# A change to a kernel

A Trainium2 kernel in raw Bass. Each change is traced through the code before it is run; then its result is given, and at the end why.

## The inputs

The reference program's inputs, by name, type and shape:

~~~text
x: float32 [32, 256, 256]
ctx_1024: float32 [32, 256, 256]
L0_xattn_Wq: float32 [256, 256]
L0_xattn_Wk: float32 [256, 256]
L0_xattn_Wv: float32 [256, 256]
L1_xattn_norm1_w: float32 [256]
L1_xattn_norm1_b: float32 [256]
L1_xattn_norm2_w: float32 [256]
L1_xattn_norm2_b: float32 [256]
L1_xattn_norm3_w: float32 [256]
L1_xattn_norm3_b: float32 [256]
L1_xattn_gamma1: float32 [256]
L1_xattn_gamma2: float32 [256]
L1_xattn_fc1_w: float32 [4, 256]
L1_xattn_fc1_b: float32 [4]
L1_xattn_fc2_w: float32 [256, 4]
L1_xattn_fc2_b: float32 [256]
~~~

## The kernel

This version passes the check below. Parts that the changes do not touch are left out, as marked.

~~~python
from contextlib import ExitStack
import concourse.bass as bass
from concourse import mybir
F32 = mybir.dt.float32
BF16 = mybir.dt.bfloat16
I32 = mybir.dt.int32
ALU = mybir.AluOpType
ACT = mybir.ActivationFunctionType
AX = mybir.AxisListType
P = 128
B = 32
N = 256
D = 256
NT = N // P
DC = D // P
TILES = B * NT
NH = 16
DK = D // NH
H = 4
U = H + 2
EPS = 1e-5
VW = 32
# ... lines 23 to 29 stand in the diff
SLOT = 64
SU = 6 * U
CO = 2 * H + 2
SC = 6 * CO
HP = [(8 * o + 2 * i + e, 8 * o + 2 * i + e + 2) for o in range(2) for e in range(2) for i in (0, 2)]
# ... lines 35 to 37 left out
for _name, _w in (("w1", 2), ("b1", 2), ("w2", 2), ("b2", 2), ("w3", 2), ("b3", 2), ("g1", 2), ("g2", 2),
                  ("even", 1), ("odd", 1), ("fc1b", H), ("a5", DC * (H + 1)), ("fc1", DC * H)):
# ... lines 40 to 42 left out
def build(nc, x, ctx, x0t, c0t, wqt, wkt, wvt, params, out):
    stack = ExitStack()
    def sb(name, shape, dt=F32):
        return stack.enter_context(nc.sbuf_tensor(name, shape, dt))
    def sem(name):
        return stack.enter_context(nc.semaphore(name))
    psum = stack.enter_context(nc.psum_tensor("psum", [P, 8 * 512], F32))
    bank = [psum[:, 512 * i:512 * (i + 1)] for i in range(8)]
    def tiles(ap, w=256):
        return ap[:, 0:2 * w].rearrange("p (a b) -> p a b", a=2)
    par = sb("par", [P, NPAR])
    ident = sb("ident", [P, P])
    identb = sb("identb", [P, P], BF16)
    sel = sb("sel", [2 * VW, NT * P], BF16)
    meanw = sb("meanw", [P, P])
    scalew = sb("scalew", [P, P])
    x0T, c0T = sb("x0T", [P, DC, N]), sb("c0T", [P, DC, N])
    wqT, wkT, wvT = (sb(n, [P, DC, D]) for n in ("wqT", "wkT", "wvT"))
    qT = sb("qT", [P, 2, N])
    kTm = sb("kTm", [P, 2, 2, N])
    v1 = sb("v1", [P, NT, NH, VW])
# ... lines 64 to 83 stand in the diff
    prodQ = sb("prodQ", [P, DC, (H + 1) ** 2])
    prodK = sb("prodK", [P, DC, U * U])
    Q = sb("Q", [P, (H + 1) ** 2])
    K = sb("K", [P, U * U])
    rA = sb("rA", [P, TILES])
    hpre = sb("hpre", [P, TILES, H])
    ha = sb("ha", [P, TILES, H + 1])
    W5 = sb("W5", [P, TILES, H + 1])
# ... lines 92 to 96 left out
    w1s, b1s = sb("w1s", [P, DC]), sb("b1s", [P, DC])
    fc1s = sb("fc1s", [P, DC, H])
    g12 = sb("g12", [P, DC])
    cut = sb("cut", [P, TILES, CO])
# ... lines 101 to 103 left out
    co = sb("co", [P, TILES, CO])
    Rt = sb("Rt", [P, DC, CO])
    Rcut = sb("Rcut", [P, DC, CO])
    stR = sb("stR", [P, DC, 2, SLOT], BF16)
    RT = sb("RT", [P, DC * P], BF16)
# ... lines 109 to 121 stand in the diff
    par_in, q_in, k_in, v_in = sem("par_in"), sem("q_in"), sem("k_in"), sem("v_in")
    consts = sem("consts")
    q_mm, k_mm, v_mm = sem("q_mm"), sem("k_mm"), sem("v_mm")
    qT_ok, kT_ok, v1_ok = sem("qT_ok"), sem("kT_ok"), sem("v1_ok")
    s0_mm, max0_ok, exp0_ok = sem("s0_mm"), sem("max0_ok"), sem("exp0_ok")
    p0_mm, o0_mm = sem("p0_mm"), sem("o0_mm")
    oT_ok = [sem("oT_first"), sem("oT_second")]
# ... lines 129 to 142 stand in the diff
    st_mm, right_ok = sem("st_mm"), sem("right_ok")
    sT_ok = [sem("sT_even"), sem("sT_odd")]
    s2_mm, max2_ok, m_mm, m_ok, s2m_mm = sem("s2_mm"), sem("max2_ok"), sem("m_mm"), sem("m_ok"), sem("s2m_mm")
    exp2_ok, o2_mm, o2_saved = sem("exp2_ok"), sem("o2_mm"), sem("o2_saved")
    o2T_ok, back_mm = sem("o2T_ok"), sem("back_mm")
    ct_mm, cT_ok, f_mm, fin_ok = sem("ct_mm"), sem("cT_ok"), sem("f_mm"), sem("fin_ok")
    out_done = sem("out_done")
# ... lines 150 to 168 stand in the diff
        return to[:, :, 0:6 * w].rearrange("p t (s k) -> p t s k", k=w)[:, :, a:a + step * (n - 1) + 1:step, :]
# ... lines 170 to 176 stand in the diff
    def couple(v, q, t, half):
        first = 8 * q + 4 * t + 2 * half
        return v[:, first:first + 2, :].rearrange("p m r -> p (m r)")
    block = stack.enter_context(nc.Block())
    @block.sync
    def _(sp):
        sp.dma_start(par[:, :], params).then_inc(par_in, 16)
# ... lines 184 to 207 stand in the diff
        count = [0]
        def link(ins, name=None):
            ins.then_inc(alg, 1)
            count[0] += 1
            dve.wait_ge(alg, count[0])
            if name:
                ALG[name] = count[0]
        def left_cuts(v, left, to, w):
            link(dve.tensor_copy(slots(to, w, SLOTS_L[0]), repeated(v, 3)))
            link(dve.tensor_tensor(left, v, to[:, :, 0:w], ALU.subtract))
            link(dve.tensor_copy(slots(to, w, SLOTS_L[1]), repeated(left, 2)))
            link(dve.tensor_tensor(to[:, :, 5 * w:6 * w], left, to[:, :, 3 * w:4 * w], ALU.subtract))
# ... lines 220 to 226 left out
        a5 = c_("a5").rearrange("p (c k) -> p c k", c=DC)
        link(dve.tensor_scalar(w1s[:, :], c_("w1"), SCALE1, None, ALU.mult))
        link(dve.tensor_scalar(b1s[:, :], c_("b1"), SCALE1, None, ALU.mult))
        link(dve.tensor_scalar(fc1s[:, :, :], c_("fc1").rearrange("p (c k) -> p c k", c=DC), 1.0 / SCALE1, None,
                               ALU.mult), "scaled")
# ... lines 232 to 234 left out
        for c in range(DC):
            link(dve.tensor_scalar(MT[:, c, 0:H + 1], a5c[:, c, :], c_("w3", c), None, ALU.mult))
            link(dve.tensor_copy(MT[:, c, U - 1:U], c_("b3", c)))
        for dst, src, n in ((prodQ, a5c, H + 1), (prodK, MT, U)):
            for c in range(DC):
                link(dve.tensor_tensor(dst[:, c, :].rearrange("p (i j) -> p i j", i=n),
                                       src[:, c, :].unsqueeze(2).to_broadcast([P, n, n]),
                                       src[:, c, :].unsqueeze(1).to_broadcast([P, n, n]), ALU.mult), "prods")
        dve.wait_ge(k_mm, 1)
        for e, m in enumerate(("even", "odd")):
            dve.tensor_scalar(kTm[:, e, :, :], tiles(bank[1]), c_(m), None, ALU.mult).then_inc(kT_ok, 1)
# ... lines 246 to 251 stand in the diff
                if p >= 2:
                    dve.wait_ge(exp0_ok, 4 * (p - 1))
# ... lines 254 to 259 stand in the diff
                    dve.wait_ge(o0_mm, p - 1)
                dve.tensor_copy(PT[:, 1, :], bank[6][:, :]).then_inc(pt0_ok[1], 1)
        dve.wait_ge(o0_mm, NHP)
        dve.tensor_copy(oT[:, 1, :], bank[1][:, :]).then_inc(oT_ok[1], 1)
        dve.wait_ge(ot_mm, 1)
        for t in range(NT):
            o = bank[5 + t][:, :].rearrange("p (h k) -> p h k", h=NH)
            dve.reciprocal(hsum[:, t, :].unsqueeze(2), o[:, :, DK:DK + 1]).then_inc(hsum_ok, 1)
        for t in range(NT):
            o = bank[5 + t][:, :].rearrange("p (h k) -> p h k", h=NH)
            dve.wait_ge(hsum_ok, t + 1)
            dve.tensor_tensor(tgt2[:, t, :].rearrange("p (h k) -> p h k", h=NH), o[:, :, 0:DK],
                              hsum[:, t, :].unsqueeze(2).to_broadcast([P, NH, DK]), ALU.mult).then_inc(tgt2_ok, 1)
        def rsqrt(v, y, t, chain):
            chain(dve.tensor_scalar(y.bitcast(I32), v.bitcast(I32), 1, None, ALU.logical_shift_right))
            chain(dve.tensor_scalar(y.bitcast(I32), y.bitcast(I32), -1.0, RSQRT_SEED, ALU.mult, ALU.add))
            for _ in range(NEWTON):
# ... lines 277 to 343 stand in the diff
            w = big[:, 0:TILES * n * n].rearrange("p (t j i) -> p t j i", t=TILES, j=n)
            link(dve.tensor_tensor(w, v.unsqueeze(2).to_broadcast([P, TILES, n, n]),
# ... lines 346 to 352 stand in the diff
        link(dve.tensor_tensor(hpre[:, :, :], oa[:, :, 0:H], spread(rA[:, :], H), ALU.mult))
        link(dve.tensor_tensor(hpre[:, :, :], hpre[:, :, :], c_("fc1b").unsqueeze(1).to_broadcast([P, TILES, H]),
                               ALU.add), "hpre")
        dve.wait_ge(gelu_ok, 1)
        quadratic(W5[:, :, :], ha[:, :, :], Q[:, :], H + 1)
        link(dve.tensor_tensor(W5[:, :, :], W5[:, :, :], ha[:, :, :], ALU.mult))
        link(dve.tensor_reduce(var[:, :], W5[:, :, :], AX.X, ALU.add))
        link(dve.tensor_scalar(var[:, :], var[:, :], EPS, None, ALU.add))
        rsqrt(var[:, :], r3[:, :], t3[:, :], link)
        link(dve.tensor_tensor(ut[:, :, 0:H + 1], ha[:, :, :], spread(r3[:, :], H + 1), ALU.mult), "u")
        quadratic(uK[:, :, :], ut, K[:, :], U)
        dve.wait_ge(zero_ok, 8)
        left_cuts(uK[:, :, :], cut[:, :, 0:U], sU[:, 0, :, :], U)
        ALG["left"] = count[0]
        def maxima(p):
# ... lines 368 to 370 left out
            dve.tensor_reduce(nm2[:, p % 2, :, 0:NT], scored(p).rearrange("p (m t k) -> p m t k", m=2, t=NT), AX.X,
                              ALU.max, negate=True).then_inc(max2_ok, 1)
        def turned(p):
            dve.wait_ge(st_mm, p + 1)
            if p >= 2:
                dve.wait_ge(s2_mm, p - 1)
            dve.tensor_copy(sT[:, 1, :], bank[6][:, 0:NT * P].bitcast(BF16)).then_inc(sT_ok[1], 1)
        def collected(q):
# ... lines 379 to 381 left out
            dve.tensor_copy(o2T[:, q % 2, :], bank[7][:, 0:N]).then_inc(o2T_ok, 1)
        def returned(q):
            dve.wait_ge(back_mm, q + 1)
            dve.tensor_copy(OB[:, 8 * q:8 * (q + 1), :],
                            bank[7][:, N:N + NT * P].rearrange("p (t k) -> p t k", k=VW)[:, :, 0:U]).then_inc(o2_saved, 1)
        turned(1)
        for p in range(PAIRS + 3):
# ... lines 389 to 392 left out
            if p < PAIRS:
                maxima(p)
            if p % 2 == 0 and 2 <= p < PAIRS - 1:
                turned(p + 1)
        returned(QUADS - 1)
        dve.wait_ge(o2_saved, QUADS)
        ob = OB[:, :, :]
        link(dve.reciprocal(rB[:, :].unsqueeze(2), ob[:, :, U - 1:U]))
        link(dve.tensor_tensor(co[:, :, H:CO - 1], ob[:, :, 0:H + 1], spread(rB[:, :], H + 1), ALU.mult))
# ... lines 402 to 411 stand in the diff
    def _(pool):
        pool.memset(ident[:, :], 0.0).then_inc(consts, 1)
        pool.memset(identb[:, :], 0.0).then_inc(consts, 1)
        pool.memset(sel[:, :], 0.0).then_inc(consts, 1)
        pool.wait_ge(consts, 3)
        pool.affine_select(out=ident[:, :], in_=ident[:, :], compare_op=ALU.not_equal, fill=1.0, base=0,
                           pattern=[[-1, P]], channel_multiplier=1).then_inc(consts, 1)
        pool.affine_select(out=identb[:, :], in_=identb[:, :], compare_op=ALU.not_equal, fill=1.0, base=0,
                           pattern=[[-1, P]], channel_multiplier=1).then_inc(consts, 1)
        for m in range(2):
            if m == 1:
# ... lines 423 to 432 stand in the diff
        pool.memset(co[:, :, CO - 1:CO], 1.0).then_inc(zero_ok, 1)
        pool.memset(stR[:, :, :, :], 0.0).then_inc(zero_ok, 1)
        pool.memset(nm2[:, :, :, :], 0.0).then_inc(zero_ok, 1)
# ... lines 436 to 463 stand in the diff
        def rlink(ins):
            ins.then_inc(right_ok, 1)
        rlink(pool.tensor_copy(slots(to, U, SLOTS_R[0]), repeated(u[:, :, :], 2)))
        rlink(pool.tensor_copy(to[:, :, 5 * U:6 * U], u[:, :, :]))
        pool.wait_ge(right_ok, 2)
        rlink(pool.tensor_tensor(cutR[:, :, :], u[:, :, :], to[:, :, 0:U], ALU.subtract))
        pool.wait_ge(right_ok, 3)
        rlink(pool.tensor_copy(slots(to, U, SLOTS_R[1]), repeated(cutR[:, :, :], 2)))
        pool.wait_ge(right_ok, 4)
        rlink(pool.tensor_tensor(to[:, :, 2 * U:3 * U], cutR[:, :, :], to[:, :, U:2 * U], ALU.subtract))
    @block.scalar
    def _(act):
# ... lines 476 to 482 stand in the diff
        for p in range(NHP + 1):
            if p == 6:
                act.wait_ge(o0_mm, NHP // 2)
                act.activation(oT[:, 0, :], bank[0][:, :], ACT.Copy).then_inc(oT_ok[0], 1)
            if p < NHP:
                for m in range(2):
# ... lines 489 to 492 left out
                    for t in range(NT):
                        act.activation(EH(n)[:, t * N:(t + 1) * N], SBANK[p % 2][m][:, t * N:(t + 1) * N], ACT.Exp,
                                       bias=hmax[:, n, t:t + 1]).then_inc(exp0_ok, 1)
            if p >= 1:
                act.wait_ge(p0_mm, 2 * p - 1)
# ... lines 498 to 531 stand in the diff
        act.activation(ha[:, :, 0:H], hpre[:, :, :], ACT.Gelu).then_inc(gelu_ok, 1)
        def turned(p):
            act.wait_ge(st_mm, p + 1)
            if p >= 2:
                act.wait_ge(s2_mm, p - 1)
            act.activation(sT[:, 0, :], bank[6][:, 0:NT * P].bitcast(BF16), ACT.Copy).then_inc(sT_ok[0], 1)
        def maxima_turned(p):
# ... lines 539 to 541 left out
            act.activation(nm2T[:, p % 2, :], bank[6][0:2 * VW, NT * P:NT * P + P // 2].bitcast(BF16), ACT.Copy).then_inc(m_ok, 1)
        def weights(p):
# ... lines 544 to 546 left out
            act.activation(PT2[:, p % 4, :, :].rearrange("p m n -> p (m n)"),
                           scored(p), ACT.Exp).then_inc(exp2_ok, 1)
# ... lines 549 to 557 left out
        for p in range(PAIRS):
# ... lines 559 to 561 left out
            act.activation(cT[:, p % 2, :], bank[4 + p % 2][:, 0:NT * P // 2].bitcast(BF16), ACT.Copy).then_inc(cT_ok, 1)
    @block.tensor
    def _(pe):
        pe.wait_ge(par_in, 16)
        pe.wait_ge(consts, 9)
        a5 = c_("a5").rearrange("p (c k) -> p c k", c=DC)
# ... lines 568 to 570 left out
        for arrived, n, w, src, b, done in ((q_in, 32, wqT, x0T, 0, q_mm), (k_in, 32, wkT, c0T, 1, k_mm)):
            pe.wait_ge(arrived, n)
# ... lines 573 to 576 left out
            last.then_inc(done, 1)
        pe.wait_ge(v_in, 16)
        for t in range(NT):
            for c in range(DC):
                last = pe.matmul(bank[2][:, t * D:(t + 1) * D], c0T[:, c, t * P:(t + 1) * P], wvT[:, c, :],
                                 start=c == 0, stop=c == DC - 1)
        last.then_inc(v_mm, 1)
        pe.wait_ge(alg, ALG["prods"])
        for dst, w, src, n in ((0, meanw, prodQ, (H + 1) ** 2), (64, scalew, prodK, U * U)):
            for c in range(DC):
                last = pe.matmul(bank[7][:, dst:dst + n], w[:, :], src[:, c, :], start=c == 0, stop=c == DC - 1)
        last.then_inc(qk_mm, 1)
        pe.wait_ge(qT_ok, 1)
# ... lines 590 to 595 stand in the diff
                    pe.wait_ge(exp0_ok, 4 * (p - 1))
                for t in range(NT):
                    for m, h in enumerate(HP[p]):
                        o, q, e = h // 8, 32 * ((h % 8) // 2), h % 2
                        last = pe.matmul(SBANK[p % 2][m][:, t * N:(t + 1) * N], qT[q:q + 32, o, t * P:(t + 1) * P],
                                         kTm[q:q + 32, e, o, :], start=True, stop=True)
                last.then_inc(s0_mm, 1)
            if 1 <= p <= NHP:
# ... lines 604 to 606 left out
                for m in range(2):
                    pe.wait_ge(exp0_ok, 4 * (p - 1) + 2 * (m + 1))
                    n = 2 * ((p - 1) % 2) + m
                    for k in range(NT):
                        for t in range(NT):
                            last = pe.transpose(bank[5 + m][:, k * N + t * P:k * N + (t + 1) * P],
                                                EH(n)[:, t * N + k * P:t * N + (k + 1) * P], ident[:, :])
                    last.then_inc(p0_mm, 1)
            if p >= 2:
                if p == 2:
                    pe.wait_ge(consts, 12)
                for m in range(2):
                    pe.wait_ge(pt0_ok[m], p - 1)
                for k in range(NT):
                    for m, h in enumerate(HP[p - 2]):
                        four, row = h // 4, VW * (h % 4)
                        last = pe.matmul(bank[four // 2][row:row + VW, (four % 2) * N:(four % 2 + 1) * N],
# ... lines 624 to 689 stand in the diff
            last = pe.transpose(bank[5][:, c * P // 2:(c + 1) * P // 2].bitcast(BF16),
                                stR[:, c, :, :].rearrange("p m r -> p (m r)"), identb[:, :])
        last.then_inc(r_mm, 1)
        pe.wait_ge(rt_ok, 1)
        def turn(p):
# ... lines 695 to 698 left out
            for side in range(2):
# ... lines 700 to 722 left out
        def shift(p):
            pe.wait_ge(m_ok, p + 1)
            for t in range(NT):
                for m in range(2):
                    rows = slice(VW * m, VW * m + NT)
                    last = pe.matmul(tiles(bank[2 * (p % 3) + m])[:, :, t * P:(t + 1) * P],
                                     sel[rows, t * P:(t + 1) * P],
                                     nm2T[rows, p % 2, :].unsqueeze(1).to_broadcast([NT, NT, P]), start=False, stop=True,
                                     skip_group_check=True)
            last.then_inc(s2m_mm, 1)
        def attend(q):
# ... lines 734 to 736 left out
            for k in range(NT):
                for i in range(4):
                    last = pe.matmul(bank[7][VW * i:VW * i + U, 0:N], u[:, 8 * q + 4 * k + i, :],
                                     PT2[:, (2 * q + i // 2) % 4, i % 2, k * N:(k + 1) * N], start=k == 0, stop=k == NT - 1,
                                     skip_group_check=True)
# ... lines 742 to 747 left out
        pe.wait_ge(alg, ALG["left"])
        pe.wait_ge(right_ok, 5)
        pe.wait_ge(zero_ok, 8)
# ... lines 751 to 777 left out
        pe.wait_ge(alg, ALG["sC"])
# ... lines 779 to 827 left out
~~~

## The check

Each version is built for the chip and then run in the instruction-level simulator with its race detector on. The run must end, and the outputs must be finite and agree with the reference within bounds. A version can fail by a data race, a semaphore race, a deadlock, NaN or inf, wrong values, a read of memory that it has not written, or a refusal by the build. The simulator fills memory that was never written with NaN and refuses most reads of bytes that still belong to an earlier tile.

## Change 1, to the kernel above

~~~diff
--- before.py
+++ after.py
@@ -23,7 +23,9 @@
 SCALE1 = float(D) ** -0.5
 RSQRT_SEED = float(0x5F3759DF)
 NEWTON = 3
-NCHAIN = 9 + 3 * NEWTON
+SLOTS = 8
+TBANK = (3, 4, 2)
+SBANK1 = (0, 1, 5)
 SLOTS_L = ((0, 1, 3), (3, 1, 2), (5, 1, 1))
 SLOTS_R = ((0, 3, 2), (1, 3, 2), (2, 1, 1))
 QUADS = B // 4
@@ -64,20 +66,19 @@
     hmax = sb("hmax", [P, 4, NT])
     hsum = sb("hsum", [P, NT, NH])
     tgt2 = sb("tgt2", [P, NT, D])
-    cN, xN = sb("cN", [P, 4, NT * D]), sb("xN", [P, 4, NT * D])
-    zc, zy = sb("zc", [P, 4, NT * D]), sb("zy", [P, 4, NT * D])
-    bn = sb("bn", [P, 2, 2, 4, 6])
-    mv = sb("mv", [P, 3, 8])
-    nmean = sb("nmean", [P, 2, 8])
-    rstd = sb("rstd", [P, 2, 8])
-    nwt = sb("nwt", [P, 2, 8])
-    vps = sb("vps", [P, 2, 8])
-    XT, FT = sb("XT", [P, 2, DC, N]), sb("FT", [P, 2, DC, N])
-    Fall = sb("Fall", [P, B * DC * N])
+    cN, xN = sb("cN", [P, SLOTS, NT * D]), sb("xN", [P, SLOTS, NT * D])
+    bn = sb("bn", [P, 4, 2, 2, 6])
+    vps = sb("vps", [P, 4, 2, 2 * NT])
+    rstd = sb("rstd", [P, 4, 2, 2 * NT])
+    minus_half = sb("minus_half", [P, 12])
+    XT = sb("XT", [P, 4, DC, 2 * N])
+    Fall = sb("Fall", [P, B, DC, N])
     nmax = sb("nmax", [P, 2, NT])
     E = sb("E", [P, 2, NT * N])
-    PT = sb("PT", [P, 2, NT * N])
-    V1 = sb("V1", [P, 4, NT, H + 1])
+    PT = sb("PT", [P, 8, NT * N])
+    vT = sb("vT", [P, N])
+    V1 = sb("V1", [P, 2, NT, 4, H + 1])
+    oTq = sb("oTq", [P, N])
     OA = sb("OA", [P, QUADS, NT, 4, H + 1])
     a5c = sb("a5c", [P, DC, H + 1])
     MT = sb("MT", [P, DC, U])
@@ -109,13 +110,13 @@
     sT = sb("sT", [P, 2, 2 * NT * P], BF16)
     nm2 = sb("nm2", [P, 2, 2, VW], BF16)
     nm2T = sb("nm2T", [2 * VW, 2, P], BF16)
-    PT2 = sb("PT2", [P, 4, 2, NT * N])
+    PT2 = PT[:, :, :].rearrange("p (a m) n -> p a m n", m=2)
     big = PT2[:, :, :, :].rearrange("p a m n -> p (a m n)")
     o2T = wqT
     OB = sb("OB", [P, TILES, U])
     rB = sb("rB", [P, TILES])
     cT = sb("cT", [P, 2, NT * P], BF16)
-    oT = sb("oT", [P, 2, DC * N])
+    oT = PT[:, 4:6, :]
     def c_(name, i=None, w=None):
         a, b = COLS[name]
         return par[:, a:b] if i is None else par[:, a + i:a + i + 1]
@@ -129,14 +130,14 @@
     ot_mm = sem("ot_mm")
     pt0_ok = [sem("pt0_even"), sem("pt0_odd")]
     hsum_ok, tgt2_ok = sem("hsum_ok"), sem("tgt2_ok")
-    c_in = [sem(f"c_in{j}") for j in range(4)]
-    x_in = [sem(f"x_in{j}") for j in range(4)]
-    y_ok, bn_ok = sem("y_ok"), sem("bn_ok")
-    stat_ok, z_ok = sem("stat_ok"), sem("z_ok")
-    xt_mm, yt_mm, XT_ok, FT_ok = sem("xt_mm"), sem("yt_mm"), sem("XT_ok"), sem("FT_ok")
-    f_saved = [sem(f"f_saved{j}") for j in range(2)]
-    s_mm, v_mm1, max_ok, exp_ok = sem("s_mm"), sem("v_mm1"), sem("max_ok"), sem("exp_ok")
-    V1_ok, p_mm, PT_ok, o_mm, o_saved = sem("V1_ok"), sem("p_mm"), sem("PT_ok"), sem("o_mm"), sem("o_saved")
+    c_in = [sem(f"c_in{j}") for j in range(SLOTS)]
+    x_in = [sem(f"x_in{j}") for j in range(SLOTS)]
+    y_first, y_ok, st_ok = sem("y_first"), sem("y_ok"), sem("st_ok")
+    vps_first, vps_ok, root_first, root_ok = sem("vps_first"), sem("vps_ok"), sem("root_first"), sem("root_ok")
+    zc_ok, zy_ok, t_mm, evac_ok = sem("zc_ok"), sem("zy_ok"), sem("t_mm"), sem("evac_ok")
+    s_mm, max_ok, exp_ok, et_mm, PT_ok = sem("s_mm"), sem("max_ok"), sem("exp_ok"), sem("et_mm"), sem("PT_ok")
+    vt_mm, vT_ok, vb_mm, V1_ok = sem("vt_mm"), sem("vT_ok"), sem("vb_mm"), sem("V1_ok")
+    oq_mm, oTq_ok, ob_mm, o_saved = sem("oq_mm"), sem("oTq_ok"), sem("ob_mm"), sem("o_saved")
     alg = sem("alg")
     mean_mm, qk_mm, gelu_ok = sem("mean_mm"), sem("qk_mm"), sem("gelu_ok")
     r_mm, rt_ok, zero_ok = sem("r_mm"), sem("rt_ok"), sem("zero_ok")
@@ -150,19 +151,15 @@
     x_d = x.rearrange("b (p t) d -> b p (t d)", t=NT)
     c_d = ctx.rearrange("b (p t) d -> b p (t d)", t=NT)
     out_d = out.rearrange("b p c n -> b p (c n)")
-    def phase(eng, step, first, last, g0, g1):
-        for i in range(first, 4 * g0):
-            step(i, i % 4, i // 4)
-        with eng.Fori(g0, g1) as g:
-            for j in range(4):
-                step(g * 4 + j, j, g)
-        for i in range(4 * g1, last):
-            step(i, i % 4, i // 4)
     PAIRS = B // 2
-    def live(i, k):
-        return not isinstance(i, int) or 0 <= i + k < B
-    def later(i, k):
-        return not isinstance(i, int) or i + k >= 0
+    EARLY = 3
+    LEAD = 1
+    def halves(v):
+        return v.rearrange("p (t d) -> p t d", t=NT)
+    def stat(pair, side, m, t, k):
+        return bn[:, pair % 4, side, m, 3 * t + k:3 * t + k + 1]
+    def root_of(pair, side, m, t):
+        return rstd[:, pair % 4, side, NT * m + t:NT * m + t + 1]
     ALG = {}
     def slots(to, w, place):
         a, step, n = place
@@ -170,7 +167,7 @@
     def repeated(v, n):
         return v.unsqueeze(2).to_broadcast([P, v.shape[1], n, v.shape[2]])
     def EH(n):
-        return E[:, n, :] if n < 2 else PT2[:, 0, n - 2, :]
+        return E[:, n, :] if n < 2 else PT2[:, 1, n - 2, :]
     SBANK = ((bank[3], bank[4]), (bank[2], bank[7]))
     def scored(p):
         return psum[:, 1024 * (p % 3):1024 * (p % 3 + 1)]
@@ -184,24 +181,15 @@
         for dst, src, arrived in ((x0T, x0t, q_in), (wqT, wqt, q_in), (c0T, c0t, k_in), (wkT, wkt, k_in),
                                   (wvT, wvt, v_in)):
             sp.dma_start(dst[:, :, :], src).then_inc(arrived, 16)
-        def step(i, j, g):
-            if live(i, 6):
-                slot = (j + 6) % 4
-                if later(i, 2):
-                    sp.wait_ge(z_ok, 4 * (i + 3))
-                sp.dma_start(cN[:, slot, :], c_d[i + 6, :, :]).then_inc(c_in[slot], 16)
-                sp.dma_start(xN[:, slot, :], x_d[i + 6, :, :]).then_inc(x_in[slot], 16)
-            if live(i, 1):
-                sp.wait_ge(FT_ok, 2 * (i + 2))
-                sp.dma_start(Fall[:, bass.ds((i + 1) * (DC * N), DC * N)],
-                             FT[:, (j + 1) % 2, :, :].rearrange("p c n -> p (c n)"))\
-                    .then_inc(f_saved[(j + 1) % 2], 16)
-        phase(sp, step, -6, B, 1, 6)
-        for s in f_saved:
-            sp.wait_ge(s, 16 * (B // 2))
+        for p in range(PAIRS):
+            if p >= SLOTS // 2:
+                sp.wait_ge(t_mm, 4 * (p - SLOTS // 2) + 4)
+            for src, dst, arrived in ((c_d, cN, c_in), (x_d, xN, x_in)):
+                for b in (2 * p, 2 * p + 1):
+                    sp.dma_start(dst[:, b % SLOTS, :], src[b, :, :]).then_inc(arrived[b % SLOTS], 16)
         for b in range(B):
             sp.wait_ge(fin_ok, b + 1)
-            sp.dma_start(out_d[b, :, :], Fall[:, b * (DC * N):(b + 1) * (DC * N)]).then_inc(out_done, 16)
+            sp.dma_start(out_d[b, :, :], Fall[:, b, :, :].rearrange("p c n -> p (c n)")).then_inc(out_done, 16)
         sp.wait_ge(out_done, 16 * B)
     @block.vector
     def _(dve):
@@ -246,6 +234,43 @@
         dve.wait_ge(qk_mm, 1)
         link(dve.tensor_copy(Q[:, :], bank[7][:, 0:(H + 1) ** 2]))
         link(dve.tensor_copy(K[:, :], bank[7][:, 64:64 + U * U]), "QK")
+        stats = [0]
+        def statistics(b, side):
+            src, arrived = ((cN, c_in), (xN, None))[side]
+            if side == 0:
+                dve.wait_ge(c_in[b % SLOTS], 16 * (b // SLOTS + 1))
+            elif b < 2:
+                dve.wait_ge(y_first, b + 1)
+            else:
+                dve.wait_ge(y_ok, b - 1)
+            dve.bn_stats(bn[:, (b // 2) % 4, side, b % 2, :],
+                         src[:, b % SLOTS, :].rearrange("p (t d) -> p d t", t=NT)).then_inc(st_ok, 1)
+            stats[0] += 1
+        def variances(p):
+            sides = slice(1, 2) if p < EARLY else slice(0, 2)
+            dve.wait_ge(st_ok, stats[0])
+            dve.tensor_scalar(vps[:, p % 4, sides, :].rearrange("p s (m t) -> p s m t", t=NT),
+                              bn[:, p % 4, sides, :, :].rearrange("p s m (t k) -> p s m t k", t=NT)[:, :, :, :, 2],
+                              1.0 / D, EPS, ALU.mult, ALU.add).then_inc(vps_ok, 1)
+        def normal(b):
+            p, m = b // 2, b % 2
+            dve.wait_ge(root_ok, p + 1)
+            for t in range(NT):
+                own = xN[:, b % SLOTS, t * D:(t + 1) * D]
+                dve.tensor_scalar(own, own, stat(p, 1, m, t, 1), root_of(p, 1, m, t), ALU.subtract, ALU.mult)\
+                    .then_inc(zy_ok, 1)
+        def output_operand(part):
+            if part == 0:
+                link(dve.tensor_tensor(g12[:, :], c_("g1"), c_("g2"), ALU.mult))
+                for c in range(DC):
+                    link(dve.tensor_scalar(Rt[:, c, 0:H], a5[:, c, 0:H], c_("g2", c), None, ALU.mult))
+                    link(dve.tensor_scalar(Rt[:, c, H:CO], MT[:, c, :], g12[:, c:c + 1], None, ALU.mult))
+                    link(dve.scalar_tensor_tensor(Rt[:, c, CO - 1:CO], a5[:, c, H:H + 1], c_("g2", c),
+                                                  Rt[:, c, CO - 1:CO], ALU.mult, ALU.add))
+                dve.wait_ge(zero_ok, 4)
+            else:
+                left_cuts(Rt[:, :, :], Rcut[:, :, :], stR[:, :, part - 1, :], CO)
+                ALG["stR"] = count[0]
         for p in range(NHP + 1):
             if p < NHP:
                 dve.wait_ge(s0_mm, p + 1)
@@ -254,6 +279,15 @@
                 for m in range(2):
                     dve.tensor_reduce(hmax[:, 2 * (p % 2) + m, :], tiles(SBANK[p % 2][m]), AX.X, ALU.max, negate=True)\
                         .then_inc(max0_ok, 1)
+                if p < 2 * EARLY:
+                    statistics(p, 0)
+                elif p == 2 * EARLY:
+                    dve.wait_ge(st_ok, 2 * EARLY)
+                    dve.tensor_scalar(vps[:, 0:EARLY, 0, :].rearrange("p q (m t) -> p q m t", t=NT),
+                                      bn[:, 0:EARLY, 0, :, :].rearrange("p q m (t k) -> p q m t k", t=NT)[:, :, :, :, 2],
+                                      1.0 / D, EPS, ALU.mult, ALU.add).then_inc(vps_first, 1)
+                if 1 <= p <= 3:
+                    output_operand(p - 1)
             if p >= 1:
                 dve.wait_ge(p0_mm, 2 * p)
                 if p >= 2:
@@ -277,67 +311,58 @@
                 chain(dve.tensor_tensor(t, y, y, ALU.mult))
                 chain(dve.scalar_tensor_tensor(t, t, -0.5, v, ALU.mult, ALU.mult))
                 chain(dve.scalar_tensor_tensor(y, t, 1.5, y, ALU.add, ALU.mult))
-        def output_operand(part):
-            if part == 0:
-                link(dve.tensor_tensor(g12[:, :], c_("g1"), c_("g2"), ALU.mult))
-                for c in range(DC):
-                    link(dve.tensor_scalar(Rt[:, c, 0:H], a5[:, c, 0:H], c_("g2", c), None, ALU.mult))
-                    link(dve.tensor_scalar(Rt[:, c, H:CO], MT[:, c, :], g12[:, c:c + 1], None, ALU.mult))
-                    link(dve.scalar_tensor_tensor(Rt[:, c, CO - 1:CO], a5[:, c, H:H + 1], c_("g2", c),
-                                                  Rt[:, c, CO - 1:CO], ALU.mult, ALU.add))
-                dve.wait_ge(zero_ok, 4)
-            else:
-                left_cuts(Rt[:, :, :], Rcut[:, :, :], stR[:, :, part - 1, :], CO)
-                ALG["stR"] = count[0]
-        def step(i, j, g):
-            if isinstance(i, int) and 1 <= i <= 3:
-                output_operand(i - 1)
-            if live(i, 4):
-                slot, pr, m = j, (j // 2) % 2, j % 2
-                dve.wait_ge(c_in[slot], g * 16 + 32)
-                dve.wait_ge(y_ok, i + 5)
-                for t in range(2 * NT):
-                    src = cN if t < NT else xN
-                    dve.bn_stats(bn[:, pr, m, t, :], src[:, slot, (t % NT) * D:(t % NT + 1) * D]).then_inc(bn_ok, 1)
+        for b in range(2):
+            dve.wait_ge(tgt2_ok, NT)
+            dve.wait_ge(x_in[b], 16)
+            dve.tensor_tensor(xN[:, b, :], xN[:, b, :], tgt2[:, :, :].rearrange("p t d -> p (t d)"), ALU.add)\
+                .then_inc(y_first, 1)
+        for p in range(EARLY):
+            statistics(2 * p, 1)
+            statistics(2 * p + 1, 1)
+            variances(p)
+            if p >= 1:
+                normal(2 * p - 2)
+                normal(2 * p - 1)
+        def maximum(b):
+            dve.wait_ge(s_mm, b + 1)
+            if b >= 2:
+                dve.wait_ge(exp_ok, 2 * b - 2)
+            dve.tensor_reduce(nmax[:, b % 2, :], tiles(bank[SBANK1[b % 3]]), AX.X, ALU.max, negate=True)\
+                .then_inc(max_ok, 1)
+        def by_batch(v, w):
+            return v.rearrange("p (t i k) -> p t i k", t=NT, i=4)[:, :, :, 0:w]
+        def values(q):
+            dve.wait_ge(vb_mm, q + 1)
+            if q >= 2:
+                dve.wait_ge(oq_mm, q - 1)
+            dve.tensor_copy(V1[:, q % 2, :, :, 0:H], by_batch(bank[6][:, 0:N], H)).then_inc(V1_ok, 1)
+        for b in range(B + 4):
+            k, m, q = b // 2, b % 2, b // 4
+            if k + 3 < PAIRS:
+                statistics(b + 6, 0)
+                statistics(b + 6, 1)
                 if m == 1:
-                    done = [(2 * g + (j + 4) // 2) * NCHAIN]
-                    def inc(ins):
-                        ins.then_inc(stat_ok, 1)
-                        done[0] = done[0] + 1
-                    def chain(ins):
-                        inc(ins)
-                        dve.wait_ge(stat_ok, done[0])
-                    half = bn[:, pr, :, :, :].rearrange("p m t s -> p (m t) s")
-                    total, apart, squares = (mv[:, k, :].unsqueeze(2) for k in range(3))
-                    if later(i, 0):
-                        dve.wait_ge(z_ok, 4 * (i + 1))
-                    dve.wait_ge(bn_ok, 4 * (i + 5))
-                    inc(dve.tensor_tensor(apart, half[:, :, 1:2], half[:, :, 4:5], ALU.subtract))
-                    inc(dve.tensor_tensor(total, half[:, :, 1:2], half[:, :, 4:5], ALU.add))
-                    chain(dve.tensor_tensor(squares, half[:, :, 2:3], half[:, :, 5:6], ALU.add))
-                    inc(dve.tensor_scalar(nmean[:, pr, :], mv[:, 0, :], -0.5, None, ALU.mult))
-                    chain(dve.tensor_tensor(apart, apart, apart, ALU.mult))
-                    chain(dve.scalar_tensor_tensor(vps[:, pr, :], mv[:, 1, :], D / 4.0, mv[:, 2, :], ALU.mult, ALU.add))
-                    chain(dve.tensor_scalar(vps[:, pr, :], vps[:, pr, :], 1.0 / D, EPS, ALU.mult, ALU.add))
-                    rsqrt(vps[:, pr, :], rstd[:, pr, :], nwt[:, pr, :], chain)
-            if live(i, 0):
-                dve.wait_ge(s_mm, i + 1)
-                if later(i, -2):
-                    dve.wait_ge(exp_ok, 2 * i - 2)
-                dve.tensor_reduce(nmax[:, j % 2, :], tiles(bank[2 + j % 2]), AX.X, ALU.max, negate=True)\
-                    .then_inc(max_ok, 1)
-                dve.wait_ge(v_mm1, i + 1)
-                if later(i, -4):
-                    dve.wait_ge(o_mm, i - 3)
-                dve.tensor_copy(V1[:, j, :, 0:H], bank[6][:, 0:NT * H].rearrange("p (t h) -> p t h", t=NT))\
-                    .then_inc(V1_ok, 1)
-            if live(i, -2):
-                dve.wait_ge(o_mm, i - 1)
-                at = ((i - 2) // 4) if isinstance(i, int) else g + (j - 2) // 4
-                dve.tensor_copy(OA[:, bass.ds(at, 1), :, (j - 2) % 4, :],
-                                bank[7][:, 0:NT * (H + 1)].rearrange("p (t k) -> p t k", t=NT).unsqueeze(1))\
-                    .then_inc(o_saved, 1)
-        phase(dve, step, -4, B + 2, 1, 7)
+                    variances(k + 3)
+            if b < B:
+                maximum(b)
+            if b % 4 == 1 and q < QUADS:
+                dve.wait_ge(vt_mm, q + 1)
+                if q >= 1:
+                    dve.wait_ge(vb_mm, q)
+                dve.tensor_copy(vT[:, :], bank[6][:, 0:N]).then_inc(vT_ok, 1)
+            if b % 4 == 2:
+                if q < QUADS:
+                    values(q)
+                if q >= 1:
+                    dve.wait_ge(oq_mm, q)
+                    if q >= 2:
+                        dve.wait_ge(ob_mm, q - 1)
+                    dve.tensor_copy(oTq[:, :], bank[7][:, 0:N]).then_inc(oTq_ok, 1)
+            if b % 4 == 3 and q >= 1:
+                dve.wait_ge(ob_mm, q)
+                dve.tensor_copy(OA[:, q - 1, :, :, :], by_batch(bank[7][:, 0:N], H + 1)).then_inc(o_saved, 1)
+            if k + 2 < PAIRS:
+                normal(b + 4)
         def spread(ap, w):
             return ap.unsqueeze(2).to_broadcast([P, TILES, w])
         def quadratic(dst, v, m, n):
@@ -346,7 +371,7 @@
                                    m.rearrange("p (j i) -> p j i", j=n).unsqueeze(1).to_broadcast([P, TILES, n, n]),
                                    ALU.mult))
             link(dve.tensor_reduce(dst, w, AX.X, ALU.add))
-        dve.wait_ge(o_saved, B)
+        dve.wait_ge(o_saved, QUADS)
         oa = OA[:, :, :, :, :].rearrange("p q t i k -> p (q t i) k")
         ut = u[:, :, :]
         link(dve.reciprocal(rA[:, :].unsqueeze(2), oa[:, :, H:H + 1]))
@@ -402,10 +427,8 @@
         link(dve.tensor_copy(co[:, :, 0:H], ha[:, :, 0:H]))
         right_cuts(co[:, :, :], cut[:, :, :], sC[:, :, :], CO)
         ALG["sC"] = count[0]
-        for s in f_saved:
-            dve.wait_ge(s, 16 * (B // 2))
         for b in range(B):
-            own = Fall[:, b * (DC * N):(b + 1) * (DC * N)]
+            own = Fall[:, b, :, :].rearrange("p c n -> p (c n)")
             dve.wait_ge(f_mm, b + 1)
             dve.tensor_tensor(own, bank[b % 4], own, ALU.add).then_inc(fin_ok, 1)
     @block.gpsimd
@@ -423,10 +446,11 @@
                 pool.wait_ge(consts, 6)
             pool.affine_select(out=sel[:, :], in_=sel[:, :], compare_op=ALU.not_equal, fill=1.0, base=-VW * m,
                                pattern=[[-1, NT], [0, P]], channel_multiplier=1).then_inc(consts, 1)
+        pool.memset(minus_half[:, :], -0.5).then_inc(consts, 1)
         pool.memset(meanw[:, :], 1.0 / D).then_inc(consts, 1)
         pool.memset(scalew[:, :], SCALE1).then_inc(consts, 1)
         pool.memset(v1[:, :, :, DK:DK + 1], 1.0).then_inc(consts, 1)
-        pool.memset(V1[:, :, :, H:H + 1], 1.0).then_inc(consts, 1)
+        pool.memset(V1[:, :, :, :, H:H + 1], 1.0).then_inc(consts, 1)
         pool.memset(v1[:, :, :, DK + 1:VW], 0.0).then_inc(consts, 1)
         pool.memset(ha[:, :, H:H + 1], 1.0).then_inc(zero_ok, 1)
         pool.memset(u[:, :, U - 1:U], 1.0).then_inc(zero_ok, 1)
@@ -436,28 +460,49 @@
         for side in range(2):
             pool.memset(sU[:, side, :, SU:SLOT], 0.0).then_inc(zero_ok, 1)
         pool.memset(sC[:, :, SC:SLOT], 0.0).then_inc(zero_ok, 1)
-        def step(i, j, g):
-            zslot, pair, m = (j + 3) % 4, ((j + 3) // 2) % 2, (j + 3) % 2
-            if live(i, 3):
-                pool.wait_ge(stat_ok, (2 * g + (j + 3) // 2 + 1) * NCHAIN)
-                if later(i, -1):
-                    pool.wait_ge(yt_mm, i)
-            if live(i, 5):
-                slot = (j + 5) % 4
-                use = g * 4 + j + 5 - slot
-                if isinstance(i, int) and i + 5 == 0:
-                    pool.wait_ge(tgt2_ok, NT)
-                pool.wait_ge(x_in[slot], use * 4 + 16)
-                pool.tensor_tensor(xN[:, slot, :], xN[:, slot, :], tgt2[:, :, :].rearrange("p t d -> p (t d)"),
-                                   ALU.add).then_inc(y_ok, 1)
-            if live(i, 3):
-                for t in range(2 * NT):
-                    src, dst = ((cN, zc) if t < NT else (xN, zy))
-                    cols = slice((t % NT) * D, (t % NT + 1) * D)
-                    k = m * 4 + t
-                    pool.tensor_scalar(dst[:, zslot, cols], src[:, zslot, cols], nmean[:, pair, k:k + 1],
-                                       rstd[:, pair, k:k + 1], ALU.add, ALU.mult).then_inc(z_ok, 1)
-        phase(pool, step, -5, B, 1, 6)
+        def add(b):
+            pool.wait_ge(x_in[b % SLOTS], 16 * (b // SLOTS + 1))
+            if b == 2:
+                pool.wait_ge(tgt2_ok, NT)
+            pool.tensor_tensor(xN[:, b % SLOTS, :], xN[:, b % SLOTS, :], tgt2[:, :, :].rearrange("p t d -> p (t d)"),
+                               ALU.add).then_inc(y_ok, 1)
+        def root(p):
+            sides = slice(1, 2) if p < EARLY else slice(0, 2)
+            n = 2 * NT * (1 if p < EARLY else 2)
+            pool.wait_ge(vps_ok, p + 1)
+            pool.tensor_tensor(rstd[:, p % 4, sides, :].rearrange("p s k -> p (s k)"),
+                               vps[:, p % 4, sides, :].rearrange("p s k -> p (s k)"), minus_half[:, 0:n], ALU.pow)\
+                .then_inc(root_ok, 1)
+        def normal(b):
+            p, m = b // 2, b % 2
+            if p < EARLY:
+                pool.wait_ge(root_first, 1)
+            else:
+                pool.wait_ge(root_ok, p + 1)
+            for t in range(NT):
+                own = cN[:, b % SLOTS, t * D:(t + 1) * D]
+                pool.tensor_scalar(own, own, stat(p, 0, m, t, 1), root_of(p, 0, m, t), ALU.subtract, ALU.mult)\
+                    .then_inc(zc_ok, 1)
+        pool.wait_ge(vps_first, 1)
+        pool.tensor_tensor(rstd[:, 0:EARLY, 0, :], vps[:, 0:EARLY, 0, :],
+                           minus_half[:, 0:EARLY * 2 * NT].rearrange("p (q k) -> p q k", q=EARLY), ALU.pow)\
+            .then_inc(root_first, 1)
+        for b in range(2 * EARLY):
+            normal(b)
+        add(2)
+        add(3)
+        root(0)
+        add(4)
+        root(1)
+        add(5)
+        for b in range(B):
+            k, m = b // 2, b % 2
+            if k + 3 < PAIRS:
+                add(b + 6)
+            if m == 0 and k + 2 < PAIRS:
+                root(k + 2)
+            if EARLY <= k + 2 < PAIRS:
+                normal(b + 4)
         pool.wait_ge(alg, ALG["u"])
         pool.wait_ge(zero_ok, 8)
         to = sU[:, 1, :, :]
@@ -476,7 +521,7 @@
         act.wait_ge(q_mm, 1)
         act.activation(qT[:, :, :], tiles(bank[0]), ACT.Copy, scale=float(DK) ** -0.5).then_inc(qT_ok, 1)
         act.wait_ge(v_mm, 1)
-        act.wait_ge(consts, 10)
+        act.wait_ge(consts, 11)
         for t in range(NT):
             act.activation(v1[:, t, :, 0:DK], bank[2][:, t * D:(t + 1) * D].rearrange("p (h k) -> p h k", h=NH),
                            ACT.Copy).then_inc(v1_ok, 1)
@@ -498,34 +543,38 @@
                 if p >= 2:
                     act.wait_ge(o0_mm, p - 1)
                 act.activation(PT[:, 0, :], bank[5][:, :], ACT.Copy).then_inc(pt0_ok[0], 1)
-        def step(i, j, g):
-            n = (j + 1) % 2
-            if live(i, 1):
-                act.wait_ge(yt_mm, i + 2)
-                if later(i, -1):
-                    act.wait_ge(s_mm, i)
-                    act.wait_ge(f_saved[n], (g * 4 + j + 1 - n) * 8)
-                for c in range(DC):
-                    act.activation(FT[:, n, c, :], bank[1][:, c * N:(c + 1) * N], ACT.Identity,
-                                   bias=c_("b2", c), scale=c_("w2", c)).then_inc(FT_ok, 1)
-                if later(i, -1):
-                    act.wait_ge(v_mm1, i)
-                for c in range(DC):
-                    act.activation(XT[:, n, c, :], bank[0][:, c * N:(c + 1) * N], ACT.Identity,
-                                   bias=b1s[:, c:c + 1], scale=w1s[:, c:c + 1]).then_inc(XT_ok, 1)
-            if live(i, 0):
-                act.wait_ge(max_ok, i + 1)
-                if later(i, -2):
-                    act.wait_ge(p_mm, i - 1)
+        def evacuate(p, side):
+            for c in range(DC):
+                n = 4 * p + 2 * side + c
+                act.wait_ge(t_mm, n + 1)
+                own = bank[TBANK[n % 3]]
+                if side == 0:
+                    if p >= 4:
+                        act.wait_ge(s_mm, 2 * (p - 4) + 2)
+                        act.wait_ge(vt_mm, (p - 4) // 2 + 1)
+                    act.activation(XT[:, p % 4, c, :], own, ACT.Identity, bias=b1s[:, c:c + 1], scale=w1s[:, c:c + 1])\
+                        .then_inc(evac_ok, 1)
+                else:
+                    act.activation(Fall[:, 2 * p:2 * p + 2, c, :], tiles(own), ACT.Identity, bias=c_("b2", c),
+                                   scale=c_("w2", c)).then_inc(evac_ok, 1)
+        evacuate(0, 0)
+        evacuate(0, 1)
+        for b in range(B + 1):
+            k, m = b // 2, b % 2
+            if k + 1 < PAIRS:
+                evacuate(k + 1, m)
+            if b >= 1:
+                act.wait_ge(et_mm, b)
+                if b >= 9:
+                    act.wait_ge(oq_mm, (b - 9) // 4 + 1)
+                act.activation(PT[:, (b - 1) % 8, :], bank[SBANK1[(b - 1) % 3]], ACT.Copy).then_inc(PT_ok, 1)
+            if b < B:
+                act.wait_ge(max_ok, b + 1)
+                if b >= 2:
+                    act.wait_ge(et_mm, b - 1)
                 for t in range(NT):
-                    act.activation(E[:, j % 2, t * N:(t + 1) * N], bank[2 + j % 2][:, t * N:(t + 1) * N], ACT.Exp,
-                                   bias=nmax[:, j % 2, t:t + 1]).then_inc(exp_ok, 1)
-            if live(i, -1):
-                act.wait_ge(p_mm, i)
-                if later(i, -3):
-                    act.wait_ge(o_mm, i - 2)
-                act.activation(PT[:, n, :], bank[4 + n][:, :], ACT.Copy).then_inc(PT_ok, 1)
-        phase(act, step, -1, B + 1, 1, 7)
+                    act.activation(E[:, b % 2, t * N:(t + 1) * N], bank[SBANK1[b % 3]][:, t * N:(t + 1) * N], ACT.Exp,
+                                   bias=nmax[:, b % 2, t:t + 1]).then_inc(exp_ok, 1)
         act.wait_ge(r_mm, 1)
         act.activation(RT[:, :], bank[5][:, 0:DC * P // 2].bitcast(BF16), ACT.Copy).then_inc(rt_ok, 1)
         act.wait_ge(alg, ALG["hpre"])
@@ -590,6 +639,18 @@
         pe.wait_ge(kT_ok, 2)
         pe.wait_ge(v1_ok, 2)
         pe.wait_ge(alg, ALG["QK"])
+        def turned(p, side):
+            z = (cN, xN)[side]
+            for c in range(DC):
+                n = 4 * p + 2 * side + c
+                if n >= 3:
+                    pe.wait_ge(evac_ok, n - 2)
+                for m in range(2):
+                    pe.wait_ge((zc_ok, zy_ok)[side], 2 * (2 * p + m) + 2)
+                    for t in range(NT):
+                        last = pe.transpose(bank[TBANK[n % 3]][:, m * N + t * P:m * N + (t + 1) * P],
+                                            z[:, (2 * p + m) % SLOTS, t * D + c * P:t * D + (c + 1) * P], ident[:, :])
+                last.then_inc(t_mm, 1)
         for p in range(NHP + 2):
             if p < NHP:
                 if p >= 2:
@@ -624,66 +685,81 @@
                                          v1[:, k, h, :], PT[:, m, k * N:(k + 1) * N],
                                          start=k == 0, stop=k == NT - 1, skip_group_check=True)
                 last.then_inc(o0_mm, 1)
+        turned(0, 0)
         for group in range(NH // 4):
             pe.wait_ge(oT_ok[group // 2], 1)
             for t in range(NT):
                 last = pe.transpose(bank[5 + t][:, group * P:(group + 1) * P],
                                     oT[:, group // 2, (group % 2) * N + t * P:(group % 2) * N + (t + 1) * P], ident[:, :])
         last.then_inc(ot_mm, 1)
-        fc1 = fc1s
-        def step(i, j, g):
-            n = (j + 1) % 2
-            if live(i, 1):
-                pe.wait_ge(z_ok, 4 * (i + 2))
-                if later(i, 0):
-                    pe.wait_ge(XT_ok, 2 * (i + 1))
-                    pe.wait_ge(FT_ok, 2 * (i + 1))
-                for b, z, done in ((0, zc, xt_mm), (1, zy, yt_mm)):
-                    for c in range(DC):
-                        for t in range(NT):
-                            last = pe.transpose(bank[b][:, c * N + t * P:c * N + (t + 1) * P],
-                                                z[:, (j + 1) % 4, t * D + c * P:t * D + (c + 1) * P], ident[:, :])
-                    last.then_inc(done, 1)
-            if live(i, 0):
-                pe.wait_ge(FT_ok, 2 * (i + 1))
-                pe.wait_ge(XT_ok, 2 * (i + 1))
-                if later(i, -2):
-                    pe.wait_ge(exp_ok, 2 * i - 2)
+        def score(b):
+            p, m = b // 2, b % 2
+            pe.wait_ge(evac_ok, 4 * p + 4)
+            if b >= 3:
+                pe.wait_ge(PT_ok, b - 2)
+            for t in range(NT):
+                for c in range(DC):
+                    last = pe.matmul(bank[SBANK1[b % 3]][:, t * N:(t + 1) * N], Fall[:, b, c, t * P:(t + 1) * P],
+                                     XT[:, p % 4, c, m * N:(m + 1) * N], start=c == 0, stop=c == DC - 1)
+            last.then_inc(s_mm, 1)
+        def weights_turned(b):
+            pe.wait_ge(exp_ok, 2 * b + 2)
+            for k in range(NT):
                 for t in range(NT):
-                    for c in range(DC):
-                        last = pe.matmul(bank[2 + j % 2][:, t * N:(t + 1) * N], FT[:, j % 2, c, t * P:(t + 1) * P],
-                                         XT[:, j % 2, c, :], start=c == 0, stop=c == DC - 1)
-                last.then_inc(s_mm, 1)
-                if later(i, -1):
-                    pe.wait_ge(V1_ok, i)
-                for t in range(NT):
-                    for c in range(DC):
-                        last = pe.matmul(bank[6][:, t * H:(t + 1) * H], XT[:, j % 2, c, t * P:(t + 1) * P],
-                                         fc1[:, c, :], start=c == 0, stop=c == DC - 1)
-                last.then_inc(v_mm1, 1)
-            if live(i, -1):
-                pe.wait_ge(exp_ok, 2 * i)
-                if later(i, -3):
-                    pe.wait_ge(PT_ok, i - 2)
-                for k in range(NT):
-                    for t in range(NT):
-                        last = pe.transpose(bank[4 + n][:, k * N + t * P:k * N + (t + 1) * P],
-                                            E[:, n, t * N + k * P:t * N + (k + 1) * P], ident[:, :])
-                last.then_inc(p_mm, 1)
-            if live(i, -2):
-                pe.wait_ge(PT_ok, i - 1)
-                pe.wait_ge(V1_ok, i - 1)
-                if later(i, -3):
-                    pe.wait_ge(o_saved, i - 2)
-                else:
-                    pe.wait_ge(alg, ALG["QK"])
-                for t in range(NT):
-                    for k in range(NT):
-                        last = pe.matmul(bank[7][:, t * (H + 1):(t + 1) * (H + 1)],
-                                         PT[:, j % 2, k * N + t * P:k * N + (t + 1) * P], V1[:, (j + 2) % 4, k, :],
-                                         start=k == 0, stop=k == NT - 1)
-                last.then_inc(o_mm, 1)
-        phase(pe, step, -1, B + 2, 1, 7)
+                    last = pe.transpose(bank[SBANK1[b % 3]][:, k * N + t * P:k * N + (t + 1) * P],
+                                        E[:, b % 2, t * N + k * P:t * N + (k + 1) * P], ident[:, :])
+            last.then_inc(et_mm, 1)
+        def project(q):
+            pe.wait_ge(evac_ok, 4 * (2 * q + 1) + 2)
+            if q == 0:
+                pe.wait_ge(tgt2_ok, NT)
+            else:
+                pe.wait_ge(V1_ok, q)
+            for c in range(DC):
+                for i in range(4):
+                    last = pe.matmul(bank[6][VW * i:VW * i + H, 0:N], fc1s[:, c, :],
+                                     XT[:, (2 * q + i // 2) % 4, c, (i % 2) * N:(i % 2 + 1) * N],
+                                     start=c == 0, stop=c == DC - 1, skip_group_check=True)
+            last.then_inc(vt_mm, 1)
+        def project_back(q):
+            pe.wait_ge(vT_ok, q + 1)
+            for t in range(NT):
+                last = pe.transpose(bank[6][:, t * P:(t + 1) * P], vT[:, t * P:(t + 1) * P], ident[:, :])
+            last.then_inc(vb_mm, 1)
+        def apply(q):
+            pe.wait_ge(PT_ok, 4 * q + 4)
+            pe.wait_ge(V1_ok, q + 1)
+            if q >= 1:
+                pe.wait_ge(o_saved, q)
+            for k in range(NT):
+                for i in range(4):
+                    last = pe.matmul(bank[7][VW * i:VW * i + H + 1, 0:N], V1[:, q % 2, k, i, :],
+                                     PT[:, (4 * q + i) % 8, k * N:(k + 1) * N], start=k == 0, stop=k == NT - 1,
+                                     skip_group_check=True)
+            last.then_inc(oq_mm, 1)
+        def apply_back(q):
+            pe.wait_ge(oTq_ok, q + 1)
+            for t in range(NT):
+                last = pe.transpose(bank[7][:, t * P:(t + 1) * P], oTq[:, t * P:(t + 1) * P], ident[:, :])
+            last.then_inc(ob_mm, 1)
+        turned(0, 1)
+        for b in range(B + 4):
+            k, m, q = b // 2, b % 2, b // 4
+            if k + 1 < PAIRS:
+                turned(k + 1, m)
+            if b < B:
+                score(b)
+            if b % 4 == 1 and q < QUADS:
+                project(q)
+            if b % 4 == 2:
+                if q < QUADS:
+                    project_back(q)
+                if q >= 1:
+                    apply(q - 1)
+            if b % 4 == 3 and q >= 1:
+                apply_back(q - 1)
+            if 1 <= b <= B:
+                weights_turned(b - 1)
         pe.wait_ge(PT_ok, B)
         pe.wait_ge(alg, ALG["stR"])
         for c in range(DC):
~~~

### Trace

1. Hunks in order.
- Constants: NCHAIN goes; SLOTS=8, TBANK=(3,4,2), SBANK1=(0,1,5) come.
- Buffers: cN/xN have 8 slots, zc/zy/FT are gone, new bn/vps/rstd/minus_half/XT/Fall/PT/vT/V1/oTq. PT2 and oT become views of PT.
- Semaphores are renamed and helpers replaced. EH(2), EH(3) move to PT slots 2, 3.
- SP: loads by pair behind `t_mm`.
- DVE: statistics, variances, y normalisation, operand work moved into the head loop.
- Pool: one more `consts` memset, then add, root, normal.
- ACT: `consts` 10 becomes 11; evacuate, exp and PT loop.
- PE: turned, score, project, apply.

2. Is the aliasing of PT sound? Head-phase E is slots 2-3, PT is 0-1, oT is 4-5. PE waits `oT_ok` and issues the ot transposes before it reaches score. ACT writes PT slot 0 after `et_mm` 1, and slot 4 later still, both behind those PE reads. Slot reuse at b=9 waits `oq_mm` 1, the apply that read slots 0-3. Big is used after `o_saved` reaches 8. No overlap found.

3. PSUM. turned(0,0) writes n=0 bank 3 and n=1 bank 4. PE at p=8 waited exp0_ok 4*7+4=32, so every head score has been read. n=2 uses bank 2; n=3 returns to bank 3 behind evac_ok 1. score(0), score(1) use banks 0, 1 after oT_ok. score(2) uses bank 5, where DVE read o: project(0) at b=1 waits `tgt2_ok` 2 first. score(3) waits PT_ok 1. The transpose of weights overwrites its own score bank after exp_ok 2b+2, and exp waited for max_ok. Banks stay apart.

4. Do partial rows in banks 6 and 7 read unwritten memory? project writes rows 32i..32i+3, while `dve.tensor_copy(vT[:, :], bank[6][:, 0:N])` reads all 128. The ot transposes filled bank 6 with four 128-column groups, and head scores filled bank 7. Old data is finite, and the unused transposed columns are dropped by `[:, :, :, 0:w]`. The four matmul rows of blocks sit in different quadrants, so each start clears only its own bits.

5. Layer norm. `bn_stats` reads (d t), t innermost, so its even and odd halves are tokens 0 and 1, fields 3t+1 mean and 3t+2 count times variance. Multiplying by 1/D gives the variance for 256 elements. Waits: early st_ok 6; pair 0 later 8; pair 1 10. y_ok counts from b=2, so `y_ok, b - 1` matches add order 2,3,4,5,6. Is minus_half ready for Pool's own root? It is the 8th consts increment. Pool waits vps_first, DVE posted that after p=1's `dve.wait_ge(zero_ok, 4)`, and Pool's fourth zero memset comes after minus_half. That closes the read.

6. Progress. DVE early p=1 needs root_ok 1; Pool root(0) needs vps_ok 1, already issued. At p=2 y_ok 4 needs add(5), behind root(1) with vps_ok 2, issued at p=1. At b=2 DVE statistics(8,0) needs c_in[0]=32, whose load waits t_mm 4, met by turned(0,*). Pool root(3) needs vps_ok 4 from DVE b=1. Middle, q=4: project at b=17 waits evac_ok 38, which is pair 9 side 0, evacuated at ACT b=16. apply(3) at b=18 waits PT_ok 16, met at ACT b=16. The tail b=34, 35 runs apply(7) and apply_back(7), giving o_saved 8. No cycle.

7. Slot reuse. bn for pair k+3 overwrites pair k-1. Its c_in wait stands behind t_mm of pair k-1, which stands behind zc and zy of that pair. XT pair 4 waits s_mm 2 and vt_mm 1. V1 at q=2 waits oq_mm 1. These hold.

8. Now the `consts` counts. Pool order was: 1-3 memsets, 4-5 ident and identb, 6-7 sel, 8 meanw, 9 scalew, 10 v1 ones, 11 V1 ones, 12 v1 zeros. It is now 8 minus_half, 9 meanw, 10 scalew, 11 v1 ones, 12 V1 ones, 13 v1 zeros. ACT was moved from 10 to 11. PE keeps `pe.wait_ge(consts, 9)` and `pe.wait_ge(consts, 12)`.

9. Does PE at p=2 race with the v1 zeros, number 13? It reads `v1[:, k, h, :]`, all 32 columns. It also waits pt0_ok[1] 1, a DVE copy at p=1 issued after DVE waited zero_ok 4, and Pool's zero_ok memsets follow the v1 zeros. That path covers 13, by way of output_operand moving into the head loop. V1 ones, 12, is covered directly.

10. Does scalew have such a path? PE reads it in `bank[7][:, dst:dst + n], w[:, :]` for the (64, scalew, prodK) entry. Its printed waits up to there are par_in, consts 9, q_in, k_in, v_in and `pe.wait_ge(alg, ALG["prods"])`. The inputs are DMAs. The alg chain is DVE work on par, a5c and MT; the first printed zero_ok wait of DVE is at p=1, after QK. ACT's consts 11 wait comes back to PE first through v1_ok, waited after qk_mm. So consts 9 releases PE when meanw is written, while `pool.memset(scalew[:, :], SCALE1)` is number 10 and nothing printed orders it before the matmul. Lines 220-226, 232-234, 568-570 and 573-576 are left out; nothing printed suggests a Pool wait in them.

11. Would it show as values? The memset is next after meanw and short, while the read stands behind loads and a long DVE chain. The data would normally be in place, so NaN is unlikely; the defect is an unordered write and read of scalew.

12. Weighing: the other paths close, and the riskiest of them, the v1 zeros, closes through zero_ok and pt0_ok. The stale consts 9 remains, and it comes early in the run. Forecast: the race detector should report the Pool memset of scalew against the PE read. The doubt is whether a hidden wait exists, or whether the detector credits increments that have already been seen.

Verdict before the run: it fails with a data race (chance of passing: 33 in 100).

### Result

The version failed with a data race.

~~~text
RaceCondition: Single-core race (core 0)
READ(scalew) without proper synchronization with prior op WRITE(scalew) which is Pool instruction #15, but this READ is only synchronized with Pool instructions through #14.
Prior Instruction I-1034 :  PL Memset out=[dt.float32@scalew_set:[[128, 128], [1, 128]]] mode=Const constant=1031798784  update:S[consts]++1
Current Instruction I-1917 :  PE Matmult out=[dt.float32@psum_set+3648:[[4096, 128], [1, 36]]] in=[dt.float32@prodK_set:[[72, 128], [1, 36]], dt.float32@scalew_set:[[128, 128], [1, 128]]] start_tensor_calc=True stop_tensor_calc=False tile_size=(128, 128) tile_position=(0, 0) 
~~~

## Trying a fix

Step 10 found it: Pool instruction #15 is the scalew memset, and the PE Matmult with prodK is covered only through #14. The `minus_half` memset shifted the counts; PE's waits must become 10 for scalew and likewise 13 for the v1 zeros, as ACT's became 11.

~~~diff
--- before.py
+++ after.py
@@ -613,5 +613,5 @@
     def _(pe):
         pe.wait_ge(par_in, 16)
-        pe.wait_ge(consts, 9)
+        pe.wait_ge(consts, 10)
         a5 = c_("a5").rearrange("p (c k) -> p c k", c=DC)
         for c in range(DC):
@@ -676,5 +676,5 @@
             if p >= 2:
                 if p == 2:
-                    pe.wait_ge(consts, 12)
+                    pe.wait_ge(consts, 13)
                 for m in range(2):
                     pe.wait_ge(pt0_ok[m], p - 1)
~~~

Count 10 now includes the scalew memset before PE's first constant is read, and 13 includes the last v1 memset. Pool posts all 13 increments without waiting for PE, so neither wait can deadlock. The remaining risk is a second fault later in the rewritten main loop, such as a slot reuse, a stale PSUM row or the `ALU.pow` values, which the early race hid. The printed waits there seem to close, so a pass is more likely than not. Chance of passing: 77 in 100.

The patched version passed the check.

The run confirms that waits of 10 and 13 pass together; it was not run on a chip. The 10 cures the fault and gives up no part of the change. The 13 was not tested alone. The cause's "must" is false for it: `pt0_ok[1]`, posted after DVE's `zero_ok` wait, already orders the v1 zeros. Moving the minus_half memset behind the v1 zeros, with ACT's wait back at 10, would also restore the numbers by the printed order.

## Why change 1 failed

The deciding rule, from the code and the message: where one engine's instructions post a semaphore's increments in order, a counted wait covers, of these increments, only those up to its number. Before the change scalew was increment 9, so `pe.wait_ge(consts, 9)` alone protected PE's read.

The Trainium skill's architecture page makes engines independent and calls unsynchronised access a real hazard, so a chip may read scalew too early. The failing version was not run on a chip.

The trace in hindsight. Steps 8 and 10 hold and decide the case. Step 10 rested on left-out lines in DVE and PE; the failing run settles that nothing there orders the pair. Step 12's doubt about credit for increments already seen is settled too: the detector gave none that closed this gap.

The patched version ran to the end without a second fault, so step 5's order for minus_half drew no message in a full run. Step 9's path for the v1 zeros was not tested alone, because the patched version also waits for 13.

To carry over. When an instruction that increments a shared counting semaphore is inserted, removed or moved ahead of others, recount every wait on that semaphore on every engine, including waits the diff does not show, and name the buffer that each number now covers.
